# A change to a kernel

A Trainium2 kernel in Tile for eight cores. Each change is traced through the code before it is run; then its result is given, and at the end why.

## The inputs

From the reference program:

~~~python
kernel_name = 'mk_macaron_d1_jaxref_r2_d80416'
_drawn_inputs = setup_float32
def setup_float32(seed: int=0):
    np.random.seed(seed)
    _w = jnp.asarray
    def _L0_attn_setup():
        import jax, jax.numpy as jnp
        import numpy as np
        BSZ, T, D, N, R = (2, 1024, 1024, 16, 128)
        key = jax.random.key(0)
        ks = jax.random.split(key, 5)
        x = jax.random.normal(ks[0], (BSZ, T, D), dtype=jnp.float32)
        W_xproj = jax.random.normal(ks[1], (R + 2 * N, D), dtype=jnp.float32) * 0.02
        W_dt = jax.random.normal(ks[2], (D, R), dtype=jnp.float32) * 0.02
        b_dt = jnp.exp(jax.random.uniform(ks[3], (D,), minval=np.log(0.001), maxval=np.log(0.1)).astype(jnp.float32))
        A_log = jax.random.normal(ks[4], (D, N), dtype=jnp.float32) * 0.01
        D_param = jnp.ones((D,), dtype=jnp.float32)
        return {'x': x, 'W_xproj': W_xproj, 'W_dt': W_dt, 'b_dt': b_dt, 'A_log': A_log, 'D_param': D_param}
    _L0_attn_in = _L0_attn_setup()
    def _L0_ffn_setup():
        import jax, jax.numpy as jnp
        import numpy as np
        TOPK = 4
        key = jax.random.key(0)
        k_x, k_a, k_b, k_w, k_bias = jax.random.split(key, 5)
        b, s, h, j, a, r = (4, 1024, 1024, 1024, 64, 16)
        x = jax.random.normal(k_x, (b, s, h), dtype=jnp.float32)
        A = jax.random.normal(k_a, (a, r, h), dtype=jnp.float32) * 0.02
        B = jax.random.normal(k_b, (a, j, r), dtype=jnp.float32) * 0.02
        W = jax.random.normal(k_w, (j, h), dtype=jnp.float32) * 0.02
        bias = jax.random.normal(k_bias, (j,), dtype=jnp.float32) * 0.02
        return {'x': x, 'A': A, 'B': B, 'W': W, 'bias': bias}
    _L0_ffn_in = _L0_ffn_setup()
    _d = {'L0_attn_x': _L0_attn_in['x'], 'L0_attn_W_xproj': _L0_attn_in['W_xproj'], 'L0_attn_W_dt': _L0_attn_in['W_dt'], 'L0_attn_b_dt': _L0_attn_in['b_dt'], 'L0_attn_A_log': _L0_attn_in['A_log'], 'L0_attn_D_param': _L0_attn_in['D_param'], 'L0_ffn_A': _L0_ffn_in['A'], 'L0_ffn_B': _L0_ffn_in['B'], 'L0_ffn_W': _L0_ffn_in['W'], 'L0_ffn_bias': _L0_ffn_in['bias']}
    _x0 = _d['L0_attn_x']
    _d['L0_attn_x'] = jax.random.normal(jax.random.fold_in(jax.random.key(0), 1), (2, 2048, 1024), dtype=_x0.dtype)
    del _x0
    return _d
def setup_float32(seed=0):
    import zlib
    import numpy as np
    out = dict(_drawn_inputs(seed))
    spreads = {'L0_attn_D_param': (1.0, 0.2)}
    factors = {'L0_attn_b_dt': 5.578, 'L0_attn_A_log': 8.0, 'L0_ffn_A': 3.11, 'L0_ffn_bias': 3.66}
    for name, (base, spread) in spreads.items():
        noise = np.random.default_rng([zlib.crc32(name.encode()), seed]).standard_normal(out[name].shape)
        drawn = base * np.exp(spread * noise) if base else spread * noise
        out[name] = jnp.asarray(drawn.astype(out[name].dtype))
    for name, factor in factors.items():
        out[name] = (out[name] * factor).astype(out[name].dtype)
    return out
def setup_inputs():
    return {k: jnp.asarray(v).astype(jnp.bfloat16) for k, v in setup_float32(0).items()}
~~~

## The kernel

This version passes the check below. Parts that the changes do not touch are left out, as marked.

~~~python
# ... lines 1 to 4 stand in the diff
ALU = mybir.AluOpType
AX = mybir.AxisListType
P = 128
D = 1024
KB = D // P
T = 2048
NS = 16
NE = 64
NR = 16
NCORE = 8
CH = 512
NCH = T // CH
TI = CH // NCORE
PAY = 3 * TI
GROUPS = [list(range(8))]
def input_shard_spec():
    quarter = ("core_a", "core_b")
    whole = ("core_a", "core_b", "hbm")
    return {
        "L0_attn_W_dt": (quarter, None),
        "L0_attn_b_dt": (quarter,),
        "L0_attn_A_log": (quarter, None),
        "L0_attn_D_param": (quarter,),
        "L0_ffn_A": (whole, None, None),
        "L0_ffn_W": (whole, None),
# ... lines 30 to 72 stand in the diff
        self.steps = []
    def op(self, eng, cost, prio, fn, **_):
        self.steps.append(fn)
    def run(self):
        for token in ORDER.split():
            if token[-1] in "avg":
                yield self.steps[int(token[:-1])], ({"a": "ACT", "v": "DVE", "g": "POOL"}[token[-1]],)
            else:
                yield self.steps[int(token)], ()
def kernel(tc, ins, outs):
    nc = tc.nc
    out = outs[0]
    x = ins["L0_attn_x"]
    pid = nc.sync.partition_id()
    with (
        tc.tile_pool(name="const", bufs=1) as const,
        tc.tile_pool(name="dram", bufs=2, space=bass.MemoryType.DRAM) as dram,
        tc.tile_pool(name="pffn", bufs=2, space=bass.MemoryType.PSUM) as pffn,
        tc.tile_pool(name="pbu", bufs=2, space=bass.MemoryType.PSUM) as pbu,
        tc.tile_pool(name="py", bufs=2, space=bass.MemoryType.PSUM) as py,
        tc.tile_pool(name="xres", bufs=2) as xres,
        tc.tile_pool(name="ffn", bufs=2) as ffn,
        tc.tile_pool(name="x1p", bufs=4) as x1p,
        tc.tile_pool(name="exch", bufs=2) as exch,
        tc.tile_pool(name="scan", bufs=2) as scan,
    ):
        def load_x(c):
            xt = xres.tile([P, D], BF, name="xin")
            for b in range(2):
                nc.sync.dma_start(
                    out=xt[b * TI:(b + 1) * TI, :],
                    in_=x[b, bass.ds(c * CH + pid * TI, TI), :],
                )
            return xt
        AT = const.tile([P, NCORE, KB, P], BF, name="AT")
        WT = const.tile([P, NCORE, KB, P], BF, name="WT")
        BT = const.tile([P, NCORE, KB, P], BF, name="BT")
        WxT = const.tile([P, KB, 160], BF, name="WxT")
        WdtT = const.tile([P, 2, P], BF, name="WdtT")
        ident = const.tile([P, P], BF, name="ident")
        ident2 = const.tile([P, P], BF, name="ident2")
        bias0 = const.tile([P, D], BF, name="bias0")
        row0 = const.tile([P, P], BF, name="row0")
        Aneg = const.tile([P, 2, NS], F32, name="Aneg")
        bdt = const.tile([P, 2], F32, name="bdt")
        diagD = const.tile([P, 2, P], BF, name="diagD")
        mhalf = const.tile([P, 1], F32, name="mhalf")
        dAs = [const.tile([P, 4, CH], F32, name=f"dA{i}") for i in range(2)]
        def stage():
            t = scan.tile([P, NCORE, 4, TI], BF, name="Cbc", bufs=4)
            return t[:].rearrange("p R n i -> p (R n i)")
        AW, Braw, own01, own2x = stage(), stage(), stage(), stage()
        zeros = const.tile([P, 512], BF, name="zeros")
        nc.vector.memset(zeros[:], 0.0)
        Araw, Wraw = AW[:, 0:D], AW[:, D:2 * D]
        owns = [t.rearrange("p (k m) -> p k m", m=P) for t in (own01[:, 0:D], own01[:, D:2 * D], own2x[:, 0:D])]
        Wx0 = own2x[:, D:2 * D]
        nc.sync.dma_start(out=Araw, in_=ins["L0_ffn_A"].rearrange("a r h -> (a r) h"))
        nc.sync.dma_start(out=Wraw, in_=ins["L0_ffn_W"][:, :])
        xin = {0: load_x(0)}
        Bf = ins["L0_ffn_B"].rearrange("a j r -> a (j r)")
        nc.sync.dma_start(out=Braw[0:NE, :], in_=Bf)
        nc.sync.dma_start(out=Braw[NE:P, 0:P * NR - 1], in_=Bf[:, 1:])
        nc.vector.memset(bias0[:], 0.0)
        Wx1 = const.tile([32, D], BF, name="Wx1")
        Wd = const.tile([P, 2, P], BF, name="Wd")
        small = const.tile([P, 2, NS + 2], BF, name="small")
        nc.sync.dma_start(out=Wx0, in_=ins["L0_attn_W_xproj"][0:P, :])
        nc.sync.dma_start(out=Wx1[:], in_=ins["L0_attn_W_xproj"][P:160, :])
        nc.sync.dma_start(out=Wd[:], in_=ins["L0_attn_W_dt"].rearrange("(c p) r -> p c r", p=P))
        nc.sync.dma_start(out=small[:, :, 0:NS], in_=ins["L0_attn_A_log"].rearrange("(c p) n -> p c n", p=P))
        nc.sync.dma_start(out=small[:, :, NS], in_=ins["L0_attn_b_dt"].rearrange("(c p) -> p c", p=P))
        nc.sync.dma_start(out=small[:, :, NS + 1], in_=ins["L0_attn_D_param"].rearrange("(c p) -> p c", p=P))
        nc.sync.dma_start(out=bias0[0:1, :], in_=ins["L0_ffn_bias"][None, :])
        xin[1] = load_x(1)
        nc.gpsimd.memset(ident[:], 1.0)
        nc.gpsimd.affine_select(
            out=ident[:], in_=ident[:], pattern=[[1, P]], compare_op=ALU.is_equal,
            fill=0.0, base=0, channel_multiplier=-1,
        )
# ... lines 153 to 158 left out
        env = {}
        pl = Recorder()
        add = pl.op
        V, A, E, G, N = "DVE", "ACT", "PE", "POOL", "NET"
        def tile(key, pool, shape, dt, name, **kw):
            env[key] = pool.tile(shape, dt, name=name, **kw)
            return env[key]
# ... lines 166 to 169 left out
        def tp_tile(key, fast, shape, dt=BF):
            return tile(key, pbu if fast else pffn, shape, dt, "bu" if fast else "acc")
        def transposes(u, ktp, ksrc, get, prio, fast, w=()):
# ... lines 173 to 183 left out
        def layernorm(u, src, prio, fast, seq=(), tfast=None):
# ... lines 185 to 187 left out
            def small(key):
                tile(("mv", u), ffn, [P, 2], F32, "mvar", bufs=3)
                tile(("rstd", u), ffn, [P, 1], F32, "rstd", bufs=3)
                tile(("nm", u), ffn, [P, 1], F32, "nm", bufs=3)
# ... lines 192 to 203 left out
            else:
                def s1():
                    small(u)
                    tile(kx, ffn, [P, D], BF, "xn", bufs=1)
# ... lines 208 to 220 left out
            def norm():
                if fast:
                    tile(kx, ffn, [P, D], BF, "xn", bufs=1)
# ... lines 224 to 228 left out
        def copy_halves(key, dkey, mk, prio, fast, post=()):
# ... lines 230 to 241 left out
        def ffn_ops(u, src, dst, mkdst, dalloc, prio, dp, fast, after=()):
# ... lines 243 to 248 left out
            copy_halves(ktp, kxT, lambda: tile(kxT, ffn, [P, KB, P], BF, "xT", bufs=1), nx(), fast, [("xT", kxT)])
            ksq, kvs, kn2 = ("sq", u), ("vsb", u), ("n2", u)
            vsh = {}
            for s in range(2):
                kv = ("vec", u, s)
                hr = slice(s * 8, (s + 1) * 8)
                def vec(k0, s=s, kv=kv):
                    if k0 == 0:
                        tile(kv, pffn, [P, 512], F32, "acc")
                    for k in range(k0, k0 + 4):
                        rhs = AT[:, :, k, s * 64:(s + 1) * 64].rearrange("p R (r a) -> p r R a", r=8)
# ... lines 260 to 263 left out
                def sqf(s=s, kv=kv, hr=hr):
                    if s == 0:
                        tile(ksq, ffn, [P, NR, NE], F32, "sq", bufs=1)
                        tile(kvs, ffn, [P, NR, NE], BF, "vsb", bufs=1)
# ... lines 268 to 286 left out
            def vsum(rs):
                if rs.start == 0:
                    env["mvec", u] = ffn.tile([P, NR, NE], BF, name="mvec", bufs=1)
# ... lines 290 to 294 left out
            def rvf(e, rs):
                if rs.start == 0:
                    tile(krv, ffn, [P, NR, NE], BF, "rv", bufs=1)
# ... lines 298 to 345 left out
            copy_halves(ktp2, krT, lambda: tile(krT, ffn, [P, KB, P], BF, "rvT", bufs=1), step[0], fast, [("rvT", krT)])
# ... lines 347 to 368 left out
        def first(c, prio, dp, fast=False, after=()):
# ... lines 370 to 380 left out
            def pay(b, e):
                if b == 0:
                    tile(kpay, exch, [P, 4, 2, PAY], BF, "pay", bufs=1)
                for bb in range(2):
                    q = slice(2 * b, 2 * b + 2)
                    cp(e,
                        env[kpay][:, q, bb, 0:2 * TI].rearrange("p q (c i) -> p q c i", c=2),
                        env["half", ktp][b][:, :, bb * TI:(bb + 1) * TI].rearrange("p (q c) i -> p q c i", c=2))
# ... lines 389 to 391 left out
            def proj(j):
# ... lines 393 to 396 left out
                for k in range(KB):
                    q, cc = divmod(k, 2)
                    nc.tensor.matmul(env["z", c][j], WxT[:, k, off:off + P], env[kpay][:, q, :, cc * TI:(cc + 1) * TI],
# ... lines 400 to 403 left out
            def rest(j, e):
                zz = env["z", c][j].rearrange("p (b i) -> p b i", b=2)
                if j == 0:
                    cp(e, env[kpay][:, :, :, 2 * TI:], zz.unsqueeze(1).to_broadcast([P, 4, 2, TI]))
                else:
                    tile(kb, exch, [P, 4, 2, TI], BF, "bcs", bufs=1)
                    cp(e,
                        env[kb][96:128], zz[96:128].unsqueeze(1).to_broadcast([32, 4, 2, TI]))
            add(A if fast else (A, V), 0.48 if fast else (0.48, 0.6), p, lambda e=A: rest(0, e), r=[kpz, (kpz, 0)], w=[kpay])
            add(V if fast else (A, V), 0.6 if fast else (0.48, 0.6), p, lambda e=V: rest(1, e), r=[kpz, (kpz, 1)], w=[kb], alloc=[("bcs", kb)])
            def send():
                U = tile(kU, exch, [P, NCORE, PAY], BF, "U", bufs=3)
                bcd = tile(("bcd", c), dram, [NCORE, 32, TI], BF, "bcd", bufs=NCH)
                with tc.collective(replica_groups=GROUPS, shared_outs=[U[:], bcd[:]], sems=2, stream=f"x{c}") as cc:
                    n1 = cc.remote_dma_broadcast_einops(
                        bcd[:], env[kb][96:128].rearrange("p q b f -> p (q b) f"), remote_sem=cc.sems[1],
                        rearrange="R p S f -> S R p f")
                    n0 = cc.remote_dma_broadcast_einops(
                        U[:], env[kpay][:].rearrange("p q b f -> p (q b) f"), remote_sem=cc.sems[0],
                        rearrange="R p S f -> S p R f")
                    cc.wait_inc(cc.sems[0], n0, acquire=[U[:]])
                    cc.wait_inc(cc.sems[1], n1, acquire=[bcd[:]])
# ... lines 426 to 429 left out
        def prep(c, p, dp, fast=False):
            kU, kBT, kpz, kd, kdx = ("U", c), ("BTt", c), ("dpz", c), ("delta", c), ("dx", c)
            def ldB():
                BTt = tile(kBT, scan, [NS, NCORE, TI], BF, "BTt")
                nc.sync.dma_start(out=BTt[:], in_=env["bcd", c][:, 0:NS, :].rearrange("R n i -> n R i"))
            add(N, 0, p, ldB, r=[("bcd", c)], w=[kBT], lat=2.2)
            def dproj(ch):
                if ch == 0:
                    tile(kpz, pbu, [P, 2, CH], F32, "bu")
                nc.tensor.matmul(env[kpz][:, ch, :], WdtT[:, ch, :], env[kU][:, :, 2 * TI:], start=True, stop=True)
# ... lines 440 to 442 left out
            def sp(chs):
                if chs[0] == 0:
                    tile(kd, scan, [P, 2, CH], F32, "delta")
# ... lines 446 to 455 left out
            if c > 0:
                def dec():
                    d = tile(kdd, scan, [P, 2, NS], F32, "dec")
                    for ch in range(2):
                        nc.scalar.activation(d[:, ch, :], Aneg[:, ch, :], ACT.Exp, scale=env[kd][:, ch, 0:1])
                    tile(("inc", c), scan, [P, 2, NS], BF, "inc")
                add(A, 0.4, p, dec, tbl=1, r=[kd], w=[kdd])
            kb, kBt = ("tpb", c), ("Bt", c)
            def trB():
                t = tp_tile(kb, fast, [P, 4, NS])
                f = env[kBT][:].rearrange("n R i -> n (R i)")
# ... lines 467 to 469 left out
            def cpB(e=V):
                tile(kBt, scan, [P, 4, NS], F32, "Bt")
# ... lines 472 to 474 left out
            def mul(e, ch):
                if ch == 0:
                    tile(kdx, scan, [P, 2, CH], BF, "dx", bufs=1)
                (nc.vector if e == V else nc.gpsimd).tensor_tensor(
                    env[kdx][:, ch, :].rearrange("p (R i) -> p R i", R=NCORE),
                    env[kd][:, ch, :].rearrange("p (R i) -> p R i", R=NCORE),
                    env[kU][:, :, ch * TI:(ch + 1) * TI], ALU.mult)
# ... lines 482 to 487 left out
            def cpD(ch, e):
                if ch == 0:
                    tile(kdT, scan, [P, 2, 4, P], BF, "dxT")
# ... lines 491 to 500 left out
        def load_group(c, g, p):
            n0 = 4 * g
            kC, kD = ("Cbc", c, g), ("diagB", c, g)
            def ldC():
                Cbc = tile(kC, scan, [P, NCORE, 4, TI], BF, "Cbc", bufs=4)
                nc.sync.dma_start(
                    out=Cbc[:].rearrange("p R n i -> p R (n i)"),
                    in_=env["bcd", c][:, NS + n0:NS + n0 + 4, :].rearrange("R n i -> R (n i)").unsqueeze(0)
                    .to_broadcast([P, NCORE, 4 * TI]))
            add("CDMA", 1.6, p, ldC, r=[("bcd", c)], w=[kC], alloc=[("Cbc", kC)], lat=2.2)
            def dg(tb, e):
                if tb == 0:
                    tile(kD, scan, [P, 4, 4, P], BF, "diagB", bufs=3)
# ... lines 514 to 527 left out
        def main(c, p0, dp):
# ... lines 529 to 537 left out
            for g in range(4):
                for ch in range(2):
                    ky = ("yp", c, ch)
                    for pr in (2 * g, 2 * g + 1):
                        idx = 4 * g + 2 * ch + pr % 2
                        n0, p = 2 * pr, p0 + idx * dp
                        if ch == 0 and pr % 2 == 0:
# ... lines 545 to 550 left out
                            elif c + 1 < NCH:
                                load_group(c + 1, g - 2, p + 1)
                        kC, kD = ("Cbc", c, g), ("diagB", c, g)
# ... lines 554 to 560 left out
                        add(A, 1.23, p, exps, tbl=1, r=[kd, (kd, ch), "Aneg"], w=[kA])
                        def bu(ch=ch, n0=n0, kbu=kbu, kD=kD):
                            t = tile(kbu, pbu, [P, 2, CH], F32, "bu")
                            for j in range(2):
                                for tb in range(4):
                                    nc.tensor.matmul(t[:, j, tb * P:(tb + 1) * P], env[kdT][:, ch, tb, :],
                                                     env[kD][:, tb, (n0 + j) % 4, :], start=True, stop=(tb > 0 or c == 0))
                                    if tb == 0 and c > 0:
                                        nc.tensor.matmul(t[:, j, 0:1], ident[:], env["inc", c][:, ch, n0 + j:n0 + j + 1],
                                                         start=False, stop=True)
                        add(E, 0.45, p - 3 * dp, bu, r=[kdT, (kdT, ch), kD] + [(kD, tb) for tb in range(4)] + ([("inc", c, ch, g)] if c else []), w=[kbu, "buseq"], alloc=[("pbu", kbu)])
                        def sc(dA=dA, kbu=kbu, kh=kh, khc=khc):
                            tile(khc, scan, [P, 2, CH], BF, "hc", bufs=4)
                            h = tile(kh, scan, [P, 2, CH], BF, "h", bufs=4)
                            nc.vector.tensor_tensor_scan(
                                h[:].rearrange("p j t -> p (j t)"), dA.rearrange("p j t -> p (j t)"),
                                env[kbu][:].rearrange("p j t -> p (j t)"), 0.0, ALU.mult, ALU.add)
                        add(V, 2.2, p, sc, r=[kA, kbu], w=[kh, khc], alloc=[("h", kh), ("hc", khc)])
                        if c + 1 < NCH:
                            def keep(e, ch=ch, n0=n0, kh=kh):
                                if ch == 0 and n0 == 0:
                                    tile(kst, scan, [P, 2, NS], F32, "hstate")
                                cp(e, env[kst][:, ch, n0:n0 + 2], env[kh][:, :, CH - 1])
                            first_st = idx == 0
                            add((A, V), (0.1, 0.08), p + 2 * dp, keep, r=[kh] + ([] if first_st else [kst]), w=[(kst, ch, g)] + ([kst] if first_st else []),
                                alloc=[("st", kst)] if first_st else [])
                        def cm(e, j, n0=n0, kh=kh, khc=khc, kC=kC):
                            (nc.vector if e == V else nc.gpsimd).tensor_tensor(
                                env[khc][:, j, :].rearrange("p (R i) -> p R i", R=NCORE),
                                env[kh][:, j, :].rearrange("p (R i) -> p R i", R=NCORE),
                                env[kC][:, :, (n0 + j) % 4, :], ALU.mult)
                        for j in range(2):
                            last = c == NCH - 1 and idx == 15
                            add((V,) if last else (G, V), (0.34,) if last else (1.11, 0.34), p + 0.5, lambda e, j=j, cm=cm: cm(e, j), r=[kh, kC],
                                w=[(khc, j)])
                        def ysum(n0=n0, khc=khc, ky=ky, ch=ch):
                            if n0 == 0:
                                tile(ky, py, [P, CH], F32, "yp")
                                nc.tensor.matmul(env[ky][:], diagD[:, ch, :], env["U", c][:, :, ch * TI:(ch + 1) * TI],
                                                 start=True, stop=False)
                            for j in range(2):
                                nc.tensor.matmul(env[ky][:], ident[:], env[khc][:, j, :], start=False, stop=(n0 + j == NS - 1))
                        add(E, 0.45, p, ysum, r=[khc, (khc, 0), (khc, 1), ("U", c), "WdtT"], w=[ky] + (["last"] if c == NCH - 1 and idx == 15 else []), alloc=[("yp", ky)] if pr == 0 else [])
            for ch in range(2):
                ky = ("yp", c, ch)
                p = p0 + (14 + ch) * dp
                kyp = ("ypay", c, ch)
                def yev(e, ky=ky, kyp=kyp, ch=ch):
                    tile(kyp, exch, [P, NCORE, TI], BF, f"ypay{ch}", bufs=1)
                    cp(e, env[kyp][:], env[ky][:].rearrange("p (S i) -> p S i", S=NCORE))
                add((A, V), (0.48, 0.6), p, yev, r=[ky], w=[kyp, ("yslot", ch)])
                def ysend(kyp=kyp, ch=ch):
                    yr = tile(("yr", c, ch), exch, [P, NCORE, TI], BF, f"yr{ch}")
                    with tc.collective(replica_groups=GROUPS, shared_outs=[yr[:]], sems=1, stream=f"y{c}{ch}") as cc:
                        ni = cc.remote_dma_broadcast_einops(yr[:], env[kyp][:], remote_sem=cc.sems[0],
                                                            rearrange="R p S f -> S p R f")
                        cc.wait_inc(cc.sems[0], ni, acquire=[yr[:]])
                add(N, 0, p, ysend, r=[kyp, ("yslot", ch)], w=[("yr", c, ch)], lat=2.8)
        def second(c, p, dp, fast=False, after=()):
            kx2, kx3 = ("x2", c), ("x3", c)
            ka = [("yacc", c, s) for s in range(2)]
            for s in range(2):
                def ya(s=s):
                    acc = tile(ka[s], pffn, [P, 512], F32, "acc")
                    nc.tensor.matmul(acc[:], ident[:], env["x1", c][:, s * 512:(s + 1) * 512], start=True, stop=False)
                    for k in range(4):
                        kk = s * 4 + k
                        nc.tensor.matmul(acc[:, k * P:(k + 1) * P],
                                         env["yr", c, kk % 2][:].rearrange("p (q b) i -> p q (b i)", b=2)[:, kk // 2],
                                         ident[:], start=False, stop=(k == 3))
                add(E, 0.45, p, ya, r=[("x1", c), ("yr", c, 0), ("yr", c, 1), *after], w=[ka[s]], alloc=[("acc", ka[s])])
                def ev(e=V if fast and s else A, s=s):
                    if s == 0:
                        tile(kx2, ffn, [P, D], BF, "x2", bufs=1)
                    sl = slice(s * 512, (s + 1) * 512)
                    cp(e, env[kx2][:, sl], env[ka[s]][:])
                add(((V if s else A) if fast else (A, V)), ((0.6 if s else 0.5) if fast else (0.5, 0.6)), p, ev, r=[ka[s]], w=[kx2, (kx2, s)], alloc=[] if s else [("x2", kx2)])
            if fast:
                warm(6, [ka[1]], [], 2, p)
            p = ffn_ops(("s", c), kx2, kx3, lambda: tile(kx3, ffn, [P, D], BF, "x3", bufs=1), [("x3", kx3)], p + dp, dp, fast, after)
# ... lines 641 to 646 stand in the diff
                        n0 = cc.remote_dma_broadcast_einops(ev, env[kx3][:, sl], remote_sem=cc.sems[0],
                                                            repeat="R p f -> S p R f")
# ... lines 649 to 655 stand in the diff
        def weights():
            for i, (raw, key) in enumerate(((Araw, "AT"), (Wraw, "WT"), (Braw, "BT"))):
                kr, kt, ko = ("raw", i), ("wtp", i), ("own", i)
                add(N, 0, -900, lambda: None, w=[kr], lat=4.0 + 0.8 * i)
                dst = (AT, WT, BT)[i]
                if i < 2:
                    def tr(i=i, raw=raw, kt=kt):
                        t = tile(kt, pbu, [P, KB, P], BF, "bu")
                        for h in range(KB):
                            nc.tensor.transpose(t[:, h, :], raw[:, h * P:(h + 1) * P], ident[:])
                    add(E, 0.86, -900 + i, tr, r=[kr], w=[kt], alloc=[("pbu", kt)])
                    def ev(h, i=i, kt=kt):
                        fn = nc.vector.tensor_copy if h else nc.scalar.copy
                        hs = slice(4 * h, 4 * h + 4)
                        if i == 0:
                            fn(owns[0][:, hs].rearrange("p k (r a) -> p k r a", r=NR),
                               env[kt][:, hs].rearrange("p k (a r) -> p k r a", r=NR))
                        else:
                            fn(owns[1][:, hs], env[kt][:, hs])
                    for h in range(2):
                        add(V if h else A, 0.5, -900 + i, lambda h=h, ev=ev: ev(h), r=[kt], w=[(ko, h), (*ko, h)])
                else:
                    add(V, 1.13, -890, lambda: nc.vector.tensor_copy(
                        owns[2], Braw.rearrange("p (j k e) -> p k j e", k=KB, e=2)[:, :, :, 0]),
                        r=[kr, ("own", 1, 0), ("own", 1, 1)], w=[(ko, 0), (ko, 1)])
                def send(i=i, dst=dst):
                    with tc.collective(replica_groups=GROUPS, shared_outs=[dst[:]], sems=1, stream=f"w{i}") as cc:
                        n = cc.remote_dma_broadcast_einops(
                            dst[:].rearrange("p R k m -> p R (k m)"), owns[i].rearrange("p k m -> p (k m)"),
                            remote_sem=cc.sems[0], repeat="R p f -> S p R f")
                        cc.wait_inc(cc.sems[0], n, acquire=[dst[:]])
                add("WDMA", 5.83, -900 + i, send, r=[(ko, 0), (ko, 1)], w=[key], lat=2.0)
        def smalls(p):
            add(N, 0, p, lambda: None, w=["wx"], lat=7.5)
            for h0 in range(0, KB, 4):
                k = ("wxtp", h0)
                def tr(h0=h0, k=k):
                    t = tile(k, pbu, [P, 4, 160], BF, "bu")
                    for h in range(4):
                        nc.tensor.transpose(t[:, h, 0:P], Wx0[:, (h0 + h) * P:(h0 + h + 1) * P], ident[:])
                        nc.tensor.transpose(t[:, h, P:160], Wx1[:, (h0 + h) * P:(h0 + h + 1) * P], ident[0:32, 0:32])
                add(E, 1.3, p, tr, r=["wx"], w=[k], alloc=[("pbu", k)])
                add(A, 0.6, p, lambda h0=h0, k=k: nc.scalar.copy(WxT[:, h0:h0 + 4, :], env[k][:]), r=[k], w=["WxT"])
            def trd():
                t = tile("wdtp", pbu, [P, 2, P], BF, "bu")
                for c in range(2):
                    nc.tensor.transpose(t[:, c, :], Wd[:, c, :], ident[:])
            add(E, 0.2, p, trd, r=["wx"], w=["wdtp"], alloc=[("pbu", "wdtp")])
            def rest():
                nc.vector.tensor_copy(WdtT[:], env["wdtp"][:])
                nc.vector.tensor_copy(bdt[:], small[:, :, NS])
                for c in range(2):
                    nc.vector.tensor_scalar_mul(diagD[:, c, :], ident[:], small[:, c, NS + 1:NS + 2])
            add(V, 0.6, p, rest, r=["wdtp"], w=["WdtT"])
            def ae():
                env["aexp"] = const.tile([P, 2, NS], F32, name="aexp")
                nc.scalar.activation(env["aexp"][:], small[:, :, 0:NS], ACT.Exp)
            add(A, 0.15, p, ae, tbl=1, r=["wx"], w=["aexp"])
            add(V, 0.1, p, lambda: nc.vector.tensor_scalar_mul(Aneg[:], env["aexp"][:], -1.0), r=["aexp"], w=["Aneg"])
        def warm(n, r, w, tag, prio):
            kt = ("warm", tag)
            def go(i):
                if i == 0:
                    tile(kt, pffn, [P, 512], F32, "acc")
                for _ in range(2):
                    nc.tensor.matmul(env[kt][:], row0[:], zeros[:], start=True, stop=True)
            for i in range(n):
                add(E, 0.44, prio, lambda i=i: go(i), r=r, w=[kt] + (w if i == n - 1 else []),
                    alloc=[] if i else [("acc", kt)])
        for c in range(2):
            env["xin", c] = xin[c]
        weights()
        smalls(-150)
        add(N, 0, 0, lambda: None, w=["zero"], lat=1.5)
        warm(12, ["zero"], [], 0, -600)
        first(0, -800, 1, fast=True)
        def preload():
            nc.scalar.activation(env["aexp"][:, 0, 0:1], bdt[:, 0:1], ACT.Softplus)
        add(A, 0.1, -750, preload, tbl=2, r=["WdtT", "Aneg", ("pay", 0), (("pay", 0), 0)], w=["aexp"])
        prep(0, -700, 1, fast=True)
        def at(i):
            c, idx = divmod(i, 16)
            return [("h", c, idx // 2 % 2, idx // 4 * 2 + idx % 2)]
        first(1, 1, 0.3, after=[("pay", 0)])
        prep(1, 0, 0.1)
        main(0, 0, 1)
        first(2, 4, 1.5, after=at(4))
        prep(2, 22, 0.1)
        main(1, 16, 1)
        second(0, 18, 1.5, after=at(17))
        first(3, 34, 0.3, after=at(18))
        prep(3, 38, 0.1)
        main(2, 32, 1)
        second(1, 36, 0.3, after=at(39))
        main(3, 48, 1)
        second(2, 48, 1.5)
# ... lines 752 to 757 stand in the diff
~~~

## The check

Each version is built for the chip and then run in the instruction-level simulator with its race detector on. The run must end, and the outputs must be finite and agree with the reference within bounds. A version can fail by a data race, a semaphore race, a deadlock, NaN or inf, wrong values, a read of memory that it has not written, or a refusal by the build. The simulator fills memory that was never written with NaN and refuses most reads of bytes that still belong to an earlier tile. Tile gives a tile its slot at its first write; tiles of one tag take their slots in the order in which the code first writes them, while other ready work may be reordered; a deadlock over slots is found when the kernel is built.

## Change 1, to the kernel above

~~~diff
--- before.py
+++ after.py
@@ -1,4 +1,5 @@
 from concourse import bass, mybir
+from concourse.replica_groups import get_cc_xor_peer_info
 BF = mybir.dt.bfloat16
 F32 = mybir.dt.float32
 ACT = mybir.ActivationFunctionType
@@ -30,43 +31,43 @@
         "L0_ffn_B": (None, whole, None),
     }
 ORDER = """
-13 307 22 10 5 0 35 23 24 25 1 6 2 3 36 4 26 7 37 27 20 28 21 8 38 16 11 39 18 29 19 30 40 31 42 32 9 33 41 34 43 14
-44 15 17 45 48 46 12 47 49 52 50 51 59 53 54 60 55 61 56 57 58 63 62 65 64 101 67 66 68 69 73 70 71 72 74 75 76 77 78
-79 80 81 82 83 84 87 102 85 103 104 86 88 204 105 106 171 89 107a 90 93 91 108 94 172v 161 162g 92 95 165g 176 164v
-163g 96 166 98 112 174g 97 175g 173v 99 177 167a 100 113 178 168a 170g 184 169g 183 109 179v 180g 191 209 185 181g 110
-111a 114 120 116 188g 115a 117 190 118 187g 121 119 216 198 182 197 192 189 122g 205a 206g 199 210 223 194g 123 124a
-208g 195g 211 217 193a 230 125 202g 200a 196 207g 126 218 308 213g 224 127a 128 201g 242 214v 309 186v 225 221g 249
-129 220g 310 203 552 130 226v 228g 256 311 131 312 212a 219a 227g 313 215 132v 231 314 232 133 229 243 315a 222 134
-250 244 233a 235g 135 320 234g 263 316 245v 136 247g 251 317 275 137 257 318 246g 321 319a 138 282 258 254g 264 139
-322 253g 248 140a 236 141a 324 276 260g 323a 325 142 259a 289 143 326 261g 328 327 145a 144a 329 146 265 330g 262 255
-147 148 377 267v 283 266a 268g 296 277 331 237 269 332a 153 280v 149 278a 279g 150 154a 284 378a 270 333 151 238g 336
-380g 240g 241v 239g 252v 290 287g 334 285a 152 291 155g 297 337 335a 271g 389 370 373 371 293v 156 272g 369 338 372
-374 375 274g 158v 292a 157a 273g 298 396 339 294g 159 382 383 381g 295 340v 379g 160a 281 301v 300g 341 384 390 286g
-302 403 410 288 342 305a 391 386g 397 343 306 387g 385a 303a 415 344 404 398 304 393g 388 392a 411a 345 394g 414a 399v
-416 346 405 400g 347 429 513 413g 422 412g 395 348v 401g 514v 406a 436 423 299v 376 417 407g 402 349a 515 408g 350
-516a 351 517 424 420g 430 409 418a 353a 419g 352a 448 354 518 437 431 427g 421 455 426g 356 355 476 425a 438 449 519
-434g 428 432a 462 433g 520 357 450 441g 358 469 361 435 521 362a 439a 359 440g 522 456 444v 452g 443 523 457 442 453g
-447a 463 360 445g 454 524v 446g 470 464 460g 529 488 623g 525 481 626g 618 614 526 615 466g 619 451v 458v 616 471 625a
-530 467g 527 482 528a 363g 531 468 533 532a 489 534 366g 502 364 535 537 536 474g 365a 465a 624a 367 459g 538 483 495
-539g 461 368a 486v 496 627 473g 490 540 485g 655 541a 475 553 542 472v 620 497 492g 484a 634 543 493g 503 544a 554
-491v 617 500g 498v 477v 628 555 550 487 504 480g 494 478a 499g 545 641 556 629 506g 635 505a 509a 501 479a 557 510 546
-507g 648 621 558 642 636 631g 622 559 660 508 632g 547 560a 643 638g 649 667 561 639g 511a 633 630a 637a 650 512 562
-674 645g 640 646g 563 661 564a 569 668 644a 653g 681 565 662 656g 651a 566 658g 659a 657g 647 669 567 664g 675 568a
-548 663a 693 665g 573 570 672g 549a 571 700 551 572 666 652g 574 670v 676 654 575g 682 576 678v 707 671v 694 677v 683
-673 577a 578 695 714 686g 758 579 685g 684a 759v 701 726 697g 679v 760 702 680 698g 761a 687 762 581 580a 763 704g 764
-582 705g 733 765 583 766 696a 584 703v 767 768 585a 708 586 715 709 699 769a 706 770 587 711v 740 771 716 727 588 774
-772 719v 718g 775 589 773a 728 747 590 734 782 776 777a 591 730g 729a 778 710a 717a 592 779 731g 783 593a 780 594a 781
-741 595 596 784v 732 597a 598a 712v 785 599 742 713 786a 720 787 600 601 834 744v 743a 745g 735 788 688 602 603 746
-604 789v 606 748 805 607v 722v 795 790 689g 749 691g 723g 605 791 608g 750v 792 690v 725g 810 751v 724g 797 801 609
-804 803 798 793 692g 802 736v 800 610v 816 752g 737v 738v 811 799 611v 794a 739 806g 721 812 822 753 796 807g 817 808g
-612 756a 809g 754a 757 818 613a 813g 755 828 823 814g 839 824 829 819g 815 845 915 820g 917 916a 830 840 825g 851 821
-835g 918a 826g 919 841 846 831g 857 827 832g 837a 920 852 847 921 843g 833 863 842g 922 858 853 923 869 844 849g 836a
-924 864 848g 859 925 838a 855g 850 926a 854g 875 865 870 927 861g 881 928 860g 871 887 856 867g 876 929 931 866g 930a
-877 893 932 872g 882 933 939 873g 934a 935 899 936 879g 937 888 938 862 878g 940 880 889 941g 868 874 883 894 890g 942
-891g 943a 885v 900 905 884g 895 947 886 901 906 897g 948 896g 892 907 949 903g 898 902g 950 908v 909v 904 911v 910 912
-944 913a 914 945 946a 951a 954 952 955 958 956 959 957 968 960 962 961 963 969 964 965 970 966 971 967 953 972 973 974
-975 976 977 980 978 979 981 984 991 982 983 985 992 986 987 993 988 989 994 990 995 997 996 998 999 1000 1001 1002
-1005 1003 1004 1006
+5 10 0 35 22 307 13 23 24 25 1 6 2 3 36 4 26 7 37 27 20 28 21 8 38 29 11 16 39 18 30 19 31 32 40 9 33 42 34 41 43 14
+44 15 17 45 48 46 12 52 49 47 50 59 51 53 60 54 55 61 56 57 63 62 65 58 64 101 67 66 68 69 73 70 71 72 74 75 76 77 78
+79 80 81 82 83 84 87 102 85 103 104 88 86 204 105 106 171 89 107a 90 93 91 108 94 172v 161 162g 92 95 165g 176 164v
+173g 96 166 98 112 163g 97 174g 99 175g 177 167a 100 113 178 168a 170g 109 169g 183 184 180g 191 209 185 181g 110 179a
+111a 114 120 116 188g 115a 117 186a 190 118 187g 182 119 121 197 189 216 192 198 122g 205g 199 210 223 207g 123 195g
+124a 208g 194v 217 193a 230 211 201g 196 128 202g 218 129 206g 212a 308 214g 224 552 242 203 309 130 219v 225 220g 249
+125 221g 310 126 213v 228g 200v 256 311 131 312 226a 127a 227g 313 231 132a 243 232 314 133 229 215 222 134 315v 233a
+235g 135 250 244 316 234g 263 317 136 236 251 245a 247g 318 257 319a 320 275 137 246g 321 138 282 252v 258 254g 139
+322 248 253g 140a 264 141a 324 276 260g 259a 323a 142 325 289 143 326 261g 328 327 144a 145a 255 146 265 330g 329 262
+148 147 237 267v 283 296 268g 277 331 270 266a 269 332a 153 284 149 280g 154a 150 378a 377 336 151 238g 240g 333 239v
+287g 278v 285v 380v 290 241v 381g 152 297 291 155g 334 279g 389 337 298 271g 338 335a 274g 396 156 293g 339 157a 373
+158v 272g 382 281 300g 369 340v 159 383 372 160a 370 374 371 301v 390 273g 341 384 294g 403 379g 295 286g 292a 302 342
+299a 391 385a 343 397 387g 410 288 305a 303a 386g 306 376 404 394v 415 304 344 392v 375 398 393g 388 422 345 395 411a
+346 416 400g 405 513 429 347 401g 413a 414g 402 514v 399a 436 408g 423 348v 406v 515 417 349a 407g 516a 350 517 412g
+351 409 424 419g 448 430 420g 353a 352a 518 437 431 455 426g 354 421 427g 418a 519 425v 449 438 434g 356 355 443 432a
+462 428 433g 520 357 450 439a 440g 358 469 361 435 521 359 441g 362v 456 522 444v 453g 655 523 451v 457 442 481 452g
+463 446g 454 445g 524v 470 460g 464 360 525 458a 488 623g 526 626g 447a 363g 614 529 471 527 625a 467g 530 465a 528a
+482 366g 619 533 531 489 532a 615 472v 620 534 364 473g 624a 537 535 536 495 466g 538 474g 502 483 367 468 539g 365a
+475 368a 486v 496 459g 627 490 540 485g 476 541a 461 484a 553 542 618 616 491v 493g 497 634 543 492g 503 544a 554 617
+499g 477v 628 555 550 487 504 478g 494 479a 545 500g 509a 498a 480a 556 510 629 507g 546 648 557 635 506g 547 505a 641
+558 621 636 632g 622 559 630a 660 642 631g 501 560a 508 643 639g 649 511a 561 637a 667 512 638g 562 650 644a 645g 674
+661 633 656g 563 640 658g 564a 662 668 681 657g 565 646g 659a 566 652g 569 693 675 669 664g 647 567 548 651a 653g 568a
+663a 573 570 549a 672g 670a 700 571 551 572 654 665g 682 574 671g 676 666 575g 673 678v 694 677a 707 683 679g 576 577a
+680 686v 701 714 685g 684v 695 758 578 759a 760 702 687 696a 697g 761a 579 726 581 762 698v 705v 704v 733 703v 582 763
+580v 764 583 584 765 766 708 767 585a 715 709 768 586 699 706 769a 710v 727 587 716 711g 588 774 740 770 589 728 590
+771 747 734 772 775 719v 773a 730g 591 729a 717v 741 718v 776 778 731g 592 777a 779 782 593a 780 594a 781 595 596 732
+784v 597a 783 598a 712v 599 735 785 713 786a 720 787 600 601 721 736v 742 737g 788 738g 688 602 789a 603 745v 606 744g
+748 743a 604 607v 795 805 790 749 689g 691g 791 690g 806a 608g 752v 792 692v 605 751v 808g 834 609 611g 746 610v 753
+750a 810 800 801 802 799 722g 739 797 798 804 756v 811 725g 816 754v 757 817 723g 803 812 793 755 724g 822 807g 612
+794a 818 613a 813g 796 839 823 917 814g 828 915 824 829 819g 815 845 916a 830 840 825g 918a 919 826g 851 920 846 841
+831g 827 857 832g 921 847 852 842g 833 863 843g 809a 922 858 820v 848g 853 821 869 923 844 849g 835a 924 864 855g 875
+859 850 925 838g 836a 837g 926a 854g 865 870 881 927 860g 928 861g 871 887 856 867g 876 929 931 930a 866g 935 893 877
+932 872g 882 933 873g 862 934a 868 936 899 879g 939 937 938 878g 940 883 941g 880 874 888 889 894 905 884g 942 885g
+943a 895 900 890g 947 891g 886 901 897g 906 892 896g 944 907 903g 945 902g 898 948 909v 911a 908v 946v 912 904 910 952
+954 913a 949 914 950 955 951a 956 957 958 960 959 962 953 968 963 961 964 969 965 966 970 967 971 972 973 974 975 976
+977 980 978 984 981 979 991 982 983 985 992 986 987 993 988 989 994 990 995 997 996 998 999 1000 1001 1002 1005 1003
+1004 1006
 """
 class Recorder:
     def __init__(self):
@@ -641,6 +642,8 @@
             for s in range(2):
                 kev = ("ev", c, s)
                 def gather(s=s, kev=kev):
+                    if fast:
+                        return
                     sl = slice(s * 512, (s + 1) * 512)
                     ev = tile(kev, exch, [P, NCORE, 512], BF, "ev", bufs=2)[:]
                     with tc.collective(replica_groups=GROUPS, shared_outs=[ev], sems=1, stream=f"o{c}{s}") as cc:
@@ -649,7 +652,7 @@
                         cc.wait_inc(cc.sems[0], n0, acquire=[ev])
                     for b in range(2):
                         for h in range(2):
-                            (nc.scalar if fast and b else nc.sync).dma_start(
+                            nc.sync.dma_start(
                                 out=out[b, c * CH:(c + 1) * CH, sl].rearrange("(R i) d -> i R d", R=NCORE)[:, 4 * h:4 * h + 4],
                                 in_=ev[b * TI:(b + 1) * TI, 4 * h:4 * h + 4])
                 add("ODMA", 6.2, p, gather, r=[(kx3, s)], w=[kev], alloc=[("ev", kev)], lat=3.0)
@@ -752,6 +755,24 @@
         warm(4, ["last"], [], 1, 0)
         second(3, 64, 1, fast=True)
         eng = mybir.EngineType
-        with tc.manual_schedule(engines={eng.PE, eng.Activation, eng.DVE}):
+        with tc.manual_schedule(engines={eng.PE, eng.Activation, eng.DVE, eng.Pool}):
             for fn, on in pl.run():
                 fn(*on)
+        x3 = env["x3", NCH - 1]
+        last = [exch.tile([P, NCORE, 512], BF, name="ev", bufs=2) for _ in range(2)]
+        with tc.collective(replica_groups=GROUPS, shared_outs=[t[:] for t in last], sems=2, stream="last") as cc:
+            for arm in tc.SwitchCoreId([eng.Pool], n=128):
+                rank = arm.logical % 8
+                root = get_cc_xor_peer_info(arm.logical, rank)
+                for s in range(2):
+                    cc.remote_dma(last[s][:, rank], x3[:, s * 512:(s + 1) * 512], remote_sem=cc.sems[s],
+                                  pid=root.peer_pid, routing_id=root.peer_routing_id, dma_engine_mask=root.peer_dma_mask)
+                if rank == 0:
+                    for s in range(2):
+                        cc.wait_inc(cc.sems[s], NCORE * 16, acquire=[last[s][:]])
+        for s in range(2):
+            for b in range(2):
+                for h in range(2):
+                    (nc.scalar if b else nc.sync).dma_start(
+                        out=out[b, (NCH - 1) * CH:, s * 512:(s + 1) * 512].rearrange("(R i) d -> i R d", R=NCORE)[:, 4 * h:4 * h + 4],
+                        in_=last[s][b * TI:(b + 1) * TI, 4 * h:4 * h + 4])
~~~

### Trace

1. The diff, in order.
- Import hunk: adds `get_cc_xor_peer_info`.
- `ORDER`: a new permutation of step numbers, with new engine letters on many tokens. It decides the emission order of the recorded steps and thereby the order of their first writes under each tag.
- `gather`: returns at once when `fast`. Only `second(3, 64, 1, fast=True)` among the printed calls is fast, so chunk 3 loses tiles `ev`, streams `o30` and `o31`, their waits, and its eight output DMAs.
- Output DMA inside `gather`: the scalar queue choice becomes `nc.sync` always; only non-fast chunks reach it.
- `manual_schedule`: Pool joins PE, Activation and DVE.
- Tail: two tiles of tag `ev` in `exch`, one collective `last` with two semaphores, a per-core switch on Pool, and eight output DMAs on the sync and scalar queues.

2. Does removing the gather leave a key unread? `add("ODMA", ..., gather, ...)` still registers the step, so step numbering is unchanged. The function returns before `env` is touched. `env["x3", NCH - 1]` is key `("x3", 3)`, which equals `kx3 = ("x3", c)` with c = 3, allocated through `lambda: tile(kx3, ffn, [P, D], BF, "x3", bufs=1)`. The tail reads it after the whole loop has emitted, so both halves have been written by then in program order, provided `ORDER` lists every step.

3. Is `ORDER` sound? It must name producers before consumers, because `env[...]` lookups happen as steps run. Spot trips: the first tokens `5 10 0 35 22 307 13` are all low setup steps or plainly early, and the weights steps `0`, `5`, `10` are three of the empty or raw steps. The end, `1002 1005 1003 1004 1006`, is the same as before. Full numbering needs `ffn_ops`, `layernorm` and the other left-out bodies, so the middle cannot be traced. A Pool order fixed by this list is the same on all eight cores, but whether it hides a slot cycle is not decided by the printed lines.

4. Slots of `ev`. Chunks 0, 1 and 2 each use two, `bufs=2`, shape [P, 8, 512] bf16, or 8192 bytes per partition. The two tail tiles have the same name, pool and shape, so they reuse the two slots after chunk 2's `ev` tiles. Pool space does not grow.

5. Who is the peer? `rank = arm.logical % 8` and `root = get_cc_xor_peer_info(arm.logical, rank)`. By its name the second argument is xored into the core id. For logical 0, rank 0: 0 ^ 0 = 0, itself. For logical 3: 3 ^ 3 = 0. For logical 7: 7 ^ 7 = 0. For logical 13: rank 5, 13 ^ 5 = 8, the first core of the next group. The peer is thus always the group's rank 0, which the variable name `root` confirms. The helper's body is not printed, and neither is its treatment of a zero xor.

6. Shapes and places of the sends. `last[s][:, rank]` is [128, 512], and `x3[:, s * 512:(s + 1) * 512]` is [128, 512]. Sender r fills column block r of the root, the same place where `repeat="R p f -> S p R f"` put a sender before. Blocks 0 to 7 are disjoint, so eight senders do not overlap on rank 0. On rank 0 every byte of both tiles is filled.

7. Semaphore on rank 0. Eight senders each raise `cc.sems[s]`; the Trainium skill's DMA page says a DMA's full completion is 16 and that only the full count means that all the data landed. 8 × 16 = 128 = `NCORE * 16`, so `cc.wait_inc(cc.sems[s], NCORE * 16, acquire=[last[s][:]])` cannot pass on a partial set. The two halves have separate semaphores, so increments of s = 0 cannot meet the wait of s = 1. The mask's effect on the increment is not printed.

8. Can a sender write into rank 0's slot while rank 0 still stores chunk 2 from it? The tail declares `shared_outs=[t[:] for t in last]` on the same `GROUPS`, the construct that guards the other remote outputs. The receiver's slot readiness goes through that call; no added line bypasses it. Its internals are not shown.

9. What do cores 1 to 7 get in `last`? Run the switch on logical 3. rank = 3, and both `cc.remote_dma` calls go to core 0, block 3. `if rank == 0:` is false, so there is no wait. No core sends to core 3: by step 5 every destination is rank 0. The local `last[0]` and `last[1]` on core 3 therefore receive zero bytes. The same holds for ranks 1, 2, 4, 5, 6 and 7.

10. Is the read then confined to rank 0? The final loop `for s in range(2): for b in range(2): for h in range(2)` stands outside the switch. Each core issues `in_=last[s][b * TI:(b + 1) * TI, 4 * h:4 * h + 4]`. On core 3, trip s = 0, b = 0, h = 0 reads partitions 0 to 63, blocks 0 to 3, of a tile that nothing wrote. The last trip (1, 1, 1) reads partitions 64 to 127, blocks 4 to 7, likewise. Those slot bytes were last filled by the `ev` tiles of chunk 2 (broadcast to every core by `repeat="R p f -> S p R f"`). They still belong to that earlier tile, which the simulator refuses.

11. Did the removed code cover this? The old `remote_dma_broadcast_einops(ev, env[kx3][:, sl], ...)` delivered to every core, with `cc.wait_inc(cc.sems[0], n0, acquire=[ev])` unconditional. Both went for chunk 3; the replacement serves one core only. If the read were allowed, cores 1 to 7 would store another chunk's rows into `out[b, 1536:2048]`. Whether only rank 0's output is compared is not in the printed lines, but the refusal applies to the read rather than to the comparison.

12. Output coordinates on rank 0: `(NCH - 1) * CH` = 1536, so 1536:2048 is 512 rows; `(R i)` splits into 8 × 64, and with h = 0 and 1 blocks 0 to 3 and 4 to 7 are covered. With b and s all eight rectangles are disjoint. The scalar queue is an HWDGE issuer, so a plain store from it is legal. Rank 0 comes out right.

13. Weighing. The sends, shapes, counts and addresses serve rank 0. On ranks 1 to 7 the eight output DMAs certainly read tiles that received nothing, over bytes of chunk 2's `ev`, on every schedule. The unseen parts of `ORDER` are only a possible fault, and wrong output on those ranks would come after the read. The forecast is a refused read of stale bytes; it would pass only if those ranks' reads were neither checked nor compared.

Verdict before the run: it reads memory that it has not written, or goes out of bounds (chance of passing: 32 in 100).

### Result

The version read memory that it had not written, or went out of bounds.

~~~text
concourse.bass_interp.WorkerFailure: Worker process crashed during simulation: 2 (exit code 1), 3 (exit code 1), 4 (exit code 1), 5 (exit code 1), 6 (exit code 1), 7 (exit code 1), 8 (exit code 1)
Worker 2 raised RuntimeError: Attempt to read data for sbuf tensor ev_3256 (id: 397) accessed memory that's potentially conflicting with
- ev_3065 (line 165, id: 377)
(The other workers' errors are in this exception's `raised`, and on stderr.)
~~~

## Why change 1 failed

Another version passed the same check. Against the failing version:

~~~diff
--- before.py
+++ after.py
@@ -17,6 +17,7 @@
 NCH = T // CH
 TI = CH // NCORE
 PAY = 3 * TI
+ARRIVED = 2 * (4 * 16 + 4 * 8)
 GROUPS = [list(range(8))]
 def input_shard_spec():
     quarter = ("core_a", "core_b")
@@ -759,20 +760,25 @@
             for fn, on in pl.run():
                 fn(*on)
         x3 = env["x3", NCH - 1]
-        last = [exch.tile([P, NCORE, 512], BF, name="ev", bufs=2) for _ in range(2)]
+        last = [scan.tile([P, NCORE, 256], BF, name="Cbc", bufs=4) for _ in range(4)]
+        for t in last:
+            nc.gpsimd.memset(t[:], 0.0)
+        arrived = 0
         with tc.collective(replica_groups=GROUPS, shared_outs=[t[:] for t in last], sems=2, stream="last") as cc:
             for arm in tc.SwitchCoreId([eng.Pool], n=128):
-                rank = arm.logical % 8
+                rank = arm.logical % NCORE
                 root = get_cc_xor_peer_info(arm.logical, rank)
-                for s in range(2):
-                    cc.remote_dma(last[s][:, rank], x3[:, s * 512:(s + 1) * 512], remote_sem=cc.sems[s],
+                if arm.logical < NCORE:
+                    arrived += 2 * root.peer_dma_mask.bit_count()
+                for h in range(4):
+                    cc.remote_dma(last[h][:, rank], x3[:, h * 256:(h + 1) * 256], remote_sem=cc.sems[h // 2],
                                   pid=root.peer_pid, routing_id=root.peer_routing_id, dma_engine_mask=root.peer_dma_mask)
                 if rank == 0:
                     for s in range(2):
-                        cc.wait_inc(cc.sems[s], NCORE * 16, acquire=[last[s][:]])
-        for s in range(2):
+                        cc.wait_inc(cc.sems[s], ARRIVED, acquire=[t[:] for t in last[2 * s:2 * s + 2]])
+        assert arrived == ARRIVED
+        for h in range(4):
             for b in range(2):
-                for h in range(2):
-                    (nc.scalar if b else nc.sync).dma_start(
-                        out=out[b, (NCH - 1) * CH:, s * 512:(s + 1) * 512].rearrange("(R i) d -> i R d", R=NCORE)[:, 4 * h:4 * h + 4],
-                        in_=last[s][b * TI:(b + 1) * TI, 4 * h:4 * h + 4])
+                (nc.scalar if b else nc.sync).dma_start(
+                    out=out[b, (NCH - 1) * CH:, h * 256:(h + 1) * 256].rearrange("(R i) d -> i R d", R=NCORE),
+                    in_=last[h][b * TI:(b + 1) * TI])
~~~

On each core the tail takes two new `ev` tiles. The only writes into them are `cc.remote_dma(last[s][:, rank], ...)` to `root`, and `get_cc_xor_peer_info(arm.logical, rank)`, by its name an xor, gives core 0 for logicals 0 to 7. So on ranks 1 to 7 nothing writes `last`, yet the final loop, outside the switch, runs `in_=last[s][b * TI:(b + 1) * TI, 4 * h:4 * h + 4]` on every core. The count announced in rank 0's arm does not hold those reads back, because the join after the switch pads the other arms up to it. The two slots of tag `ev` still belong to earlier tiles, likely chunk 2's. Workers 2 to 8, by their number the seven non-root cores, crashed; the one error printed, worker 2's, refuses the read of `ev_3256` against `ev_3065`. The deciding rule, a refused read of an earlier tile's bytes, comes from the check's text and the message.

In the passing kernel `repeat="R p f -> S p R f"` filled `ev` on every core, and `acquire=[ev]` held the stores.

The repair's `nc.gpsimd.memset(t[:], 0.0)` writes all four `Cbc` tiles on every core first. Ranks 1 to 7 then store zeros and still pass, so their chunk 3 is likely not compared. The memset silences this fault rather than giving those ranks data. Without the memset a chip would likely store stale rows there (not run); on this evidence only the checker objects to that read.

The trace in hindsight. The forecast was right. Steps 9 and 10 decided it, with step 5's xor.
- Step 7, "8 × 16 = 128": the repair asserts `arrived == ARRIVED`, 2 × (64 + 32) = 192 per semaphore for two sends per sender. One send per sender therefore gives likely 96, so 128 is never met.
- Step 12, "Rank 0 comes out right": rank 0's stores would likely wait for ever (not run). The passing version waits for 192. Step 13 repeats the fault where it says that the "counts" serve rank 0.
- Step 1, "Only `second(3, 64, 1, fast=True)` among the printed calls is fast": `first(0, -800, 1, fast=True)` and `prep(0, -700, 1, fast=True)` are too.

Step 3 rested on left-out lines and step 8 on unprinted internals. The result shows that the build and the new `ORDER` got as far as the simulated tail.

To carry over. When a broadcast to all cores becomes a send to one root, check that each core's later reads of the receive tile sit behind a write on that same core. Also recount the root's wait from each sender's `dma_engine_mask` rather than from a flat 16.
